# Two transformer layers: windowed attention with quantized FFN, linear attention with experts

A Trainium2 kernel in raw Bass, and a series of changes to it. Each change is traced through the code, then its result is given.

The kernel runs eight batches through two layers as a two-stage pipeline: iteration t does the windowed attention of batch t and, for batch t - 1, the quantized FFN, the linear attention and the mixture of experts. Each engine has its own instruction stream over B + 1 iterations; SyncE moves data, TensorE fills the eight PSUM banks A, O, F and MB, and ScalarE, VectorE and GpSimd empty banks or do elementwise work. Ordering is by hand: instructions raise named semaphores, and `have(eng, name, b, k)` waits for `b * n + k + 1`, or for the full count of batch b when k is absent. Waits on batch b - 1 protect buffers and banks that are used again, and they are skipped when that batch is negative. A one-time setup in iteration 0, finished by `setup_rows` at t = 1, folds weights and context sums into `AT`, `BV`, `arow`, `brow`, `urow` and `prow`.

## The inputs

The reference program's inputs, by name, type and shape:

~~~text
x: float32 [8, 256, 128]
ctx_1024: float32 [8, 256, 128]
L0_xattn_wq: float32 [128, 128]
L0_xattn_bq: float32 [128]
L0_xattn_wk: float32 [128, 128]
L0_xattn_bk: float32 [128]
L0_xattn_wv: float32 [128, 128]
L0_xattn_bv: float32 [128]
L0_xattn_wo: float32 [128, 128]
L0_xattn_bo: float32 [128]
L0_ffn_w1: float32 [512, 128]
L0_ffn_conv_w: float32 [512, 1, 3]
L0_ffn_conv_b: float32 [512]
L0_ffn_w2: float32 [128, 512]
L1_xattn_Wq: float32 [128, 1024]
L1_xattn_bq: float32 [1024]
L1_xattn_Wk: float32 [128, 1024]
L1_xattn_bk: float32 [1024]
L1_xattn_Wv: float32 [128, 1024]
L1_xattn_bv: float32 [1024]
L1_xattn_Wo: float32 [1024, 128]
L1_xattn_bo: float32 [128]
L1_ffn_gate_kernel: float32 [128, 16]
L1_ffn_gate_bias: float32 [16]
L1_ffn_w_gate: float32 [16, 128, 64]
L1_ffn_w_up: float32 [16, 128, 64]
L1_ffn_w_down: float32 [16, 64, 128]
L1_ffn_sw_gate: float32 [128, 128]
L1_ffn_sw_up: float32 [128, 128]
L1_ffn_sw_down: float32 [128, 128]
~~~

## The kernel

This version passes the check below. Parts that the changes do not touch are left out, as marked.

~~~python
from contextlib import ExitStack
import numpy as np
import concourse.bass as bass
from concourse import mybir
F32 = mybir.dt.float32
BF16 = mybir.dt.bfloat16
ALU = mybir.AluOpType
ACT = mybir.ActivationFunctionType
AX = mybir.AxisListType
P = 128
B, S = 8, 256
T = S // P
H0, D0 = 16, 8
WIN = 64
NB = S // WIN
KEYS = 2 * WIN
QT = 32
KT = WIN + QT
HG = 4
PARTS = 3
COMBOS = [(0, 0), (0, 1), (1, 0), (0, 2), (2, 0), (1, 1)]
ROWS = len(COMBOS) * D0
HC = 4
# ... lines 24 to 26 left out
EC = E * M1 // P
MC = EC + 1
TOPK, GROUPS, TOPG, GSCALE = 4, 4, 2, 2.5
EG = E // GROUPS
LN_EPS, Q_EPS = 1e-5, 1e-5
MAGIC = 1.5 * 2.0 ** 23
MASKED = -1e30
GONE = -1e30
PICKED = -2e30
SCALE0 = float(D0) ** -0.5
SCALE1 = float(D1) ** -0.5
INPUTS = ["x", "ctx", "ctxT", "wq", "bq", "wk", "bk", "wv", "bv", "wo", "bo",
          "w1", "cw", "cb", "w2", "Wq", "bq1", "Wk", "bk1", "Wv", "bv1", "Wo", "bo1",
          "gk", "gb", "mg", "mu", "md"]
COUNT = {"x_in": 16, "ctxT_in": 16, "ctx_in": 16, "qk_rows": 16 * 2 * len(COMBOS), "max_rows": 32, "out_st": 16,
# ... lines 42 to 54 left out
def layers_kernel(nc, a, out):
    ctx = ExitStack()
    with ctx:
        def sb(name, shape, dt=F32):
            return ctx.enter_context(nc.sbuf_tensor(name, shape, dt))
        def ps(name, shape, dt=F32):
            return ctx.enter_context(nc.psum_tensor(name, shape, dt))
        sem = {n: ctx.enter_context(nc.semaphore(n)) for n in COUNT}
        loaded = {n: ctx.enter_context(nc.semaphore("ld_" + n)) for n in ("l0", "ffn", "l1", "moe")}
        s_const = ctx.enter_context(nc.semaphore("s_const"))
        s_setv = ctx.enter_context(nc.semaphore("s_setv"))
        s_setp = ctx.enter_context(nc.semaphore("s_setp"))
        s_seta = ctx.enter_context(nc.semaphore("s_seta"))
        s_gate2 = ctx.enter_context(nc.semaphore("s_gate2"))
        s_rows = ctx.enter_context(nc.semaphore("s_rows"))
        def have(eng, name, b, k=None):
            n = COUNT[name]
            if isinstance(b, int):
                if b >= 0:
                    eng.wait_ge(sem[name], b * n + (n if k is None else k + 1))
            else:
                eng.wait_ge(sem[name], b * n + (n if k is None else k + 1))
        wq, wk, wv, wo = (sb(n, [P, P]) for n in ("wq_s", "wk_s", "wv_s", "wo_s"))
        bq, bk, bv = (sb(n, [P, 1]) for n in ("bq_s", "bk_s", "bv_s"))
# ... lines 79 to 88 left out
        AT, BV = sb("AT", [P, H1, P]), sb("BV", [P, H1, P])
# ... lines 90 to 115 left out
        Q = sb("Q", [ROWS + 2, H0, S], BF16)
        K = sb("K", [ROWS + 2, H0, WIN + S], BF16)
        V = sb("V", [P, NB, H0 // HG, HG, HG * D0])
        mx = sb("mx", [P, H0, T])
        nhl = sb("nhl", [H0 * T, 2, P], BF16)
        PT = sb("PT", [P, 2, H0, WIN])
# ... lines 122 to 138 left out
        G = sb("G", [P, P])
        PG = sb("PG", [P, H1, P])
        uslot = sb("uslot", [H1, P])
        M = sb("M", [P, P])
# ... lines 143 to 160 left out
        A = [ps(f"A{i}", [P, 512]) for i in range(2)]
        O = ps("O", [P, 2, S])
        F = [ps(f"F{i}", [P, 512]) for i in range(2)]
        MB = [ps(f"M{i}", [P, 512]) for i in range(3)]
        block = ctx.enter_context(nc.Block())
        L0_LOADS = [(wq, "wq"), (wk, "wk"), (bq, "bq"), (bk, "bk"), (wv, "wv"), (bv, "bv"), (wo, "wo")]
        FFN_LOADS = [(w1, "w1"), (w2, "w2"), (cw, "cw"), (cb, "cb")]
        L1_LOADS = [(Wq, "Wq"), (Wk, "Wk"), (bq1, "bq1"), (bk1, "bk1"), (Wv, "Wv"), (bv1, "bv1"), (Wo, "Wo")]
        MOE_LOADS = [(gk, "gk"), (mg, "mg"), (mu, "mu"), (md, "md")]
        N_L0 = 16 * (len(L0_LOADS) + 1)
        N_FFN = 16 * len(FFN_LOADS)
        N_L1 = 16 * (len(L1_LOADS) + 2)
        N_MOE = 16 * (len(MOE_LOADS) + 1)
        C_ALL = 36
        SV_WQ = 7 + C1
        SV_BD = SV_WQ + 5
        SV_ROWS = SV_BD + 17
        SV_END = SV_ROWS + 9
        @block.sync
        def _(sp):
            def load_x(b):
                have(sp, "xres", b - 1)
                have(sp, "l1_xn", b - 1)
                sp.dma_start(x_s[:, :, :], a["x"][b].rearrange("(t p) d -> p t d", p=P)).then_inc(sem["x_in"], 16)
            def load_ctxT(b):
                have(sp, "v_ps", b - 1)
                sp.dma_start(ctxT[:, WIN:], a["ctxT"][b]).then_inc(sem["ctxT_in"], 16)
            def load_ctx(b):
                have(sp, "g_ps", b - 1)
                sp.dma_start(ctxn[:, :, :], a["ctx"][b].rearrange("(t p) d -> p t d", p=P)).then_inc(sem["ctx_in"], 16)
            def spread_parts(b):
                have(sp, "parts", b)
                have(sp, "st_ps", b - 1)
                for c, (pq, pk) in enumerate(COMBOS):
                    sp.dma_start(Q[D0 * c:D0 * c + D0, :, :], parts[:, pq, 0, :]).then_inc(sem["qk_rows"], 16)
                    sp.dma_start(K[D0 * c:D0 * c + D0, :, WIN:], parts[:, pk, 1, :]).then_inc(sem["qk_rows"], 16)
            def spread_max(b):
                have(sp, "max_lo", b)
                for part in range(2):
                    sp.dma_start(Q[ROWS + part:ROWS + part + 1, :, :], nhl[:, part, :]).then_inc(sem["max_rows"], 16)
            def store(b):
                have(sp, "out_sb", b)
                sp.dma_start(out[b].rearrange("(t p) d -> p t d", p=P), y[:, :, :]).then_inc(sem["out_st"], 16)
            load_x(0)
            for t_, n in L0_LOADS:
                sp.dma_start(t_[tuple([slice(None)] * len(t_.shape))], a[n]).then_inc(loaded["l0"], 16)
            sp.dma_start(bo[:, :], a["bo"].partition_broadcast(P)).then_inc(loaded["l0"], 16)
            sp.wait_ge(s_const, 1)
            load_ctxT(0)
            load_ctx(0)
            for t_, n in FFN_LOADS:
                sp.dma_start(t_[tuple([slice(None)] * len(t_.shape))], a[n]).then_inc(loaded["ffn"], 16)
            for t_, n in L1_LOADS:
                sp.dma_start(t_[tuple([slice(None)] * len(t_.shape))], a[n]).then_inc(loaded["l1"], 16)
            sp.dma_start(bo1[:, :], a["bo1"].partition_broadcast(P)).then_inc(loaded["l1"], 16)
            sp.dma_start(ctx_all[:, :, :], a["ctxT"].rearrange("b p s -> p b s")).then_inc(loaded["l1"], 16)
            for t_, n in MOE_LOADS:
                sp.dma_start(t_[tuple([slice(None)] * len(t_.shape))], a[n]).then_inc(loaded["moe"], 16)
            sp.dma_start(gb[:, :], a["gb"].partition_broadcast(P)).then_inc(loaded["moe"], 16)
            sp.wait_ge(s_const, C_ALL)
            def regroup():
                sp.wait_ge(s_setv, SV_ROWS + 8)
                for src, dst in ((uflat, urow), (pflat, prow)):
                    for b_ in range(B):
                        sp.dma_start(dst[:, b_, :], src[b_:b_ + 1, :]).then_inc(s_rows, 16)
            def iteration(t, first, last):
                if not last:
                    spread_parts(t)
                    spread_max(t)
                if first:
                    regroup()
                if isinstance(t, int):
                    if t >= 2:
                        store(t - 2)
                    if t + 1 < B:
                        load_x(t + 1)
                        load_ctxT(t + 1)
                    if 1 <= t < B:
                        load_ctx(t)
            for t in range(B + 1):
                iteration(t, t == 0, t == B)
            store(B - 1)
            have(sp, "out_st", B - 1)
        @block.gpsimd
        def _(pool):
            done = [0]
            def step(ins):
                done[0] += 1
                ins.then_inc(s_const, 1)
                pool.wait_ge(s_const, done[0])
            step(pool.memset(ctxT[:, 0:WIN], 0.0))
            for m_ in (ident, identb):
                step(pool.memset(m_[:, :], 0.0))
# ... lines 254 to 283 left out
            for k in range(PARTS):
                m_ = pick[32 * k:32 * k + 32, :, :, :]
                step(pool.affine_select(out=m_, in_=m_, compare_op=ALU.is_equal, fill=0.0, base=0,
                                        pattern=[[-2, EC], [-1, 2], [0, M1]], channel_multiplier=1))
            step(pool.memset(mhalf[:, :], -0.5))
            step(pool.memset(cparts[:, :, :, :], 0.0))
            assert done[0] == C_ALL, done[0]
            def norm(p, b):
                have(pool, p + "_mv", b)
                pool.tensor_scalar(lve[p][:, :], lmv[p][:, :, 1], LN_EPS, None, ALU.add).then_inc(sem[p + "_ve"], 1)
                have(pool, p + "_ve", b)
                have(pool, p + "_xn", b - 1)
                pool.tensor_tensor(lrs[p][:, :], lve[p][:, :], mhalf[:, :], ALU.pow).then_inc(sem[p + "_rs"], 1)
            def residual(b):
                have(pool, "x_in", b)
                have(pool, "x1", b - 1)
                pool.tensor_tensor(xres[:, :, :], x_s[:, :, :], bo[:, None, :].broadcast_to([P, T, P]), ALU.add)\
                    .then_inc(sem["xres"], 1)
# ... lines 302 to 304 left out
                have(pool, "split_r", b)
                have(pool, "qk_rows", b - 1)
                pool.tensor_copy(parts[:, 1, :, :], rem[:, :, :]).then_inc(sem["split_mid"], 1)
                have(pool, "split_mid", b)
                pool.tensor_tensor(parts[:, 2, :, :], rem[:, :, :], parts[:, 1, :, :], ALU.subtract)\
                    .then_inc(sem["parts"], 1)
            def residual2(b):
                have(pool, "x2", b)
                have(pool, "x3", b - 1)
                pool.tensor_tensor(x2res[:, :, :], x2[:, :, :], bo1[:, None, :].broadcast_to([P, T, P]), ALU.add)\
                    .then_inc(sem["x2res"], 1)
            pool.wait_ge(loaded["l0"], N_L0)
            for t in range(B + 1):
                if t < B:
                    norm("l1", t)
                    residual(t)
                    split(t)
                if t >= 1:
                    if t == 1:
                        pool.wait_ge(loaded["l1"], N_L1)
                    norm("l2", t - 1)
                    residual2(t - 1)
                    norm("l3", t - 1)
                    norm("l4", t - 1)
        @block.scalar
        def _(act):
            def evac(dst, src, after, name):
                return nc.scalar.activation(dst, src, ACT.Copy)
            def front(b):
                have(act, "xnT_ps", b)
                have(act, "qk_ps", b - 1)
                nc.scalar.activation(xnT[:, :], A[0][:, 0:S], ACT.Copy).then_inc(sem["xnT_sb"], 1)
                have(act, "qk_ps", b)
                have(act, "qk_rows", b - 1)
                for i, (bias, scale) in enumerate(((bqs, SCALE0), (bk, 1.0))):
                    nc.scalar.activation(qk[:, i, :], A[1][:, S * i:S * i + S], ACT.Identity, bias=bias[:, :],
                                         scale=scale).then_inc(sem["qk_sb"], 1)
                    nc.scalar.activation(parts[:, 0, i, :], A[1][:, S * i:S * i + S], ACT.Identity, bias=bias[:, :],
                                         scale=scale).then_inc(sem["qk_sb"], 1)
            def exps(b):
                for k in range(2 * NB):
                    n = k // 2
                    have(act, "st_ps", b, k)
                    have(act, "pv_ps", b, n - 2) if n >= 2 else have(act, "pv_ps", b - 1, n + 2)
                    nc.scalar.activation(PT[:, n % 2, 8 * (k % 2):8 * (k % 2) + 8, :].rearrange("p h q -> p (h q)"),
                                         A[k % 2][:, :], ACT.Exp).then_inc(sem["probs"], 1)
            def ffn_in(b):
                have(act, "q1T_ps", b)
                have(act, "h_ps", b - 1)
                nc.scalar.activation(q1T[:, :], F[0][:, 0:P].bitcast(BF16), ACT.Copy).then_inc(sem["q1T_sb"], 1)
                have(act, "q1b_ps", b)
                have(act, "h_sb", b - 1)
                nc.scalar.activation(q1b[:, :], F[1][:, 0:S], ACT.Copy).then_inc(sem["q1b_sb"], 1)
            def ffn_mid(b):
                for c in range(HC):
                    have(act, "h_sb", b, c // 2)
                    have(act, "hT_ps", b - 1)
                    have(act, "q2_big", b - 1)
                    nc.scalar.activation(hc[:, c, :], hs[:, c, 1:S + 1], ACT.Identity, bias=cb[:, c:c + 1],
                                         scale=cw[:, c, 1:2]).then_inc(sem["c_mid"], 1)
                have(act, "c_all", b)
                have(act, "q2_int", b - 1)
                nc.scalar.activation(th[:, :, :], hc[:, :, :], ACT.Tanh, scale=0.5).then_inc(sem["th"], 1)
            def ffn_out(b):
                have(act, "q2b_ps", b)
                have(act, "q2_big", b - 1)
                nc.scalar.activation(q2b[:, :], F[0][:, 0:S], ACT.Copy).then_inc(sem["q2b_sb"], 1)
            def gram(b):
                have(act, "g_ps", b)
                have(act, "p_ps", b - 1)
                nc.scalar.activation(G[:, :], MB[0][:, 0:P], ACT.Copy).then_inc(sem["g_sb"], 1)
                for k in range(4):
                    have(act, "p_ps", b, k)
                    have(act, "m_ps", b - 1)
                    nc.scalar.activation(PG[:, 4 * k:4 * k + 4, :].rearrange("p h j -> p (h j)"), MB[1 + k % 2][:, :],
                                         ACT.Copy).then_inc(sem["p_sb"], 1)
            def layer1(b):
                have(act, "x3T_ps", b)
                have(act, "a_ps", b - 1)
                nc.scalar.activation(x3T[:, :], MB[1][:, 0:S], ACT.Copy, bias=1.0).then_inc(sem["x3T_sb"], 1)
                have(act, "x4T_ps", b)
                have(act, "gu_ps", b - 1)
                nc.scalar.activation(x4T[:, :], MB[0][:, 0:S], ACT.Copy).then_inc(sem["x4T_sb"], 1)
                have(act, "lg_ps", b)
                have(act, "gate", b - 1)
                nc.scalar.activation(lth[:, :, :].rearrange("p t e -> p (t e)"), MB[1][:, 0:T * E], ACT.Tanh,
                                     scale=0.5).then_inc(sem["lg_th"], 1)
                have(act, "cT_ps", b)
                have(act, "cb_ps", b - 1)
                nc.scalar.activation(cT[:, :], MB[2][0:96, 0:P].bitcast(BF16), ACT.Copy).then_inc(sem["cT_sb"], 1)
                for c in range(MC):
                    have(act, "gu_ps", b, c)
                    have(act, "m_a", b, c - 2) if c >= 2 else have(act, "m_a", b - 1)
                    nc.scalar.activation(gth[:, c % 2, :], MB[c % 2][:, 0:S], ACT.Tanh, scale=0.5)\
                        .then_inc(sem["g_th"], 1)
            act.wait_ge(loaded["l0"], N_L0)
            nc.scalar.activation(bqs[:, :], bq[:, :], ACT.Copy, scale=SCALE0).then_inc(s_seta, 1)
            act.wait_ge(s_seta, 1)
            def setup():
                for k in range(8):
                    r, odd = k // 2, k % 2
                    act.wait_ge(s_setp, 2 + r)
                    dst = (AT if r < 2 else BV)[:, 8 * (r % 2) + odd:8 * (r % 2) + 8:2, :]
                    nc.scalar.activation(dst, MB[odd][:, :].rearrange("p (h j) -> p h j", j=P), ACT.Copy, scale=SCALE1 if k < 4 else 1.0)\
                        .then_inc(s_seta, 1)
            for t in range(B + 1):
                if t < B:
                    front(t)
                if t == 0:
                    setup()
                if t >= 1:
                    gram(t - 1)
                    ffn_in(t - 1)
                if t < B:
                    exps(t)
                if t >= 1:
                    ffn_mid(t - 1)
                    ffn_out(t - 1)
                    layer1(t - 1)
        @block.tensor
        def _(pe):
            def front(b):
                have(pe, "l1_xn", b)
                have(pe, "x1", b - 1)
                for t in range(T):
                    last = pe.transpose(A[0][:, P * t:P * t + P], xn["l1"][:, t, :], ident[:, :])
                last.then_inc(sem["xnT_ps"], 1)
                have(pe, "xnT_sb", b)
                have(pe, "ctxT_in", b)
                have(pe, "probs", b - 1)
                pe.matmul(A[1][:, 0:S], wq[:, :], xnT[:, :], start=True, stop=True)
                pe.matmul(A[1][:, S:2 * S], wk[:, :], ctxT[:, WIN:], start=True, stop=True).then_inc(sem["qk_ps"], 1)
                for n in range(NB):
                    last = pe.matmul(A[0][:, P * n:P * n + P], ctxT[:, WIN * n:WIN * n + KEYS], wv[:, :],
                                     start=True, stop=True)
                last.then_inc(sem["v_ps"], 1)
            def row_scores(b):
                have(pe, "qk_rows", b)
                for k in range(8):
# ... lines 444 to 447 left out
                    elif k == 1:
                        have(pe, "v_sb", b)
                    else:
                        have(pe, "rowmax", b, k - 2)
                    pe.matmul(bank[:, 0:HG * KT], identb[:, :], mask_s[:, t:t + 1, :].broadcast_to([P, HG, KT]),
                              start=True, stop=False, skip_group_check=True)
                    for h in range(HG):
                        for j in range(P // QT):
                            q0 = P * t + QT * j
                            last = pe.matmul(bank[QT * j:QT * j + QT, KT * h:KT * h + KT],
                                             Q[0:ROWS, HG * hg + h, q0:q0 + QT], K[0:ROWS, HG * hg + h, q0:q0 + KT],
                                             start=False, stop=(h == HG - 1), skip_group_check=True)
                    last.then_inc(sem["s_ps"], 1)
            def max_rows(b):
                have(pe, "rowmax", b)
                pe.transpose(A[1][0:H0 * T, 0:P], mx[:, :, :].rearrange("p h t -> p (h t)"), ident[:, :])\
                    .then_inc(sem["maxT_ps"], 1)
            def key_scores(b, k):
                n, half = k // 2, k % 2
                if k == 0:
                    have(pe, "max_rows", b)
                if k == 1:
                    have(pe, "max_lo", b)
                if k >= 2:
                    have(pe, "probs", b, k - 2)
                bank = A[k % 2]
                pe.matmul(bank[:, :], identb[:, :], mask_t[:, min(n, 1):min(n, 1) + 1, :].broadcast_to([P, 8, WIN]),
                          start=True, stop=False, skip_group_check=True)
                for h in range(8):
                    last = pe.matmul(bank[:, WIN * h:WIN * h + WIN], K[:, 8 * half + h, WIN * n:WIN * n + KEYS],
                                     Q[:, 8 * half + h, WIN * n:WIN * n + WIN], start=False, stop=(h == 7),
                                     skip_group_check=True)
                last.then_inc(sem["st_ps"], 1)
            def values(b, n):
# ... lines 482 to 485 left out
                for what in range(2):
                    for h in range(HG):
                        for g in range(H0 // HG):
                            w = V[:, n, g, h, :] if what == 0 else denom[:, h, :]
                            last = pe.matmul(O[32 * g:32 * g + 32, what, WIN * n:WIN * n + WIN], w,
                                             PT[:, n % 2, HG * g + h, :], start=(h == 0), stop=(h == HG - 1),
                                             skip_group_check=True)
                last.then_inc(sem["pv_ps"], 1)
            def out_proj(b):
                have(pe, "o_sb", b)
                have(pe, "probs", b)
                for t in range(T):
                    last = pe.matmul(A[0][:, P * t:P * t + P], oT[:, P * t:P * t + P], wo[:, :], start=True, stop=True)
                last.then_inc(sem["op_ps"], 1)
            def ffn_in(b):
                have(pe, "q1_int", b)
                have(pe, "q2b_sb", b - 1)
                for t in range(T):
                    last = pe.transpose(F[0][:, 0:P].bitcast(BF16)[:, P * t:P * t + P], int1[:, t, :], identb[:, :])
                last.then_inc(sem["q1T_ps"], 1)
                have(pe, "q1_inv", b)
                have(pe, "x2", b - 1)
                for t in range(T):
                    last = pe.matmul(F[1][:, P * t:P * t + P], iv1[:, t:t + 1].broadcast_to([P, P]), ident[:, :],
                                     start=True, stop=True)
                last.then_inc(sem["q1b_ps"], 1)
# ... lines 512 to 521 left out
            def ffn_turn(b):
                have(pe, "silu", b)
                for t in range(T):
                    have(pe, "h_sb", b, t)
                    for c in range(HC):
                        last = pe.transpose(F[t][:, P * c:P * c + P], hc[:, c, P * t:P * t + P], ident[:, :])
                    last.then_inc(sem["hT_ps"], 1)
# ... lines 529 to 535 left out
            def ffn_down(b):
                have(pe, "q2_int", b)
                have(pe, "q2_max", b)
                for t in range(T):
                    for c in range(HC):
                        last = pe.matmul(F[1][:, P * t:P * t + P], int2[:, c, P * t:P * t + P], w2q[:, P * c:P * c + P],
                                         start=(c == 0), stop=(c == HC - 1), skip_group_check=True)
                last.then_inc(sem["f_ps"], 1)
            def gram(b):
                have(pe, "ctx_in", b)
                have(pe, "g_th", b - 1)
                have(pe, "out_sb", b - 1)
                have(pe, "m_b", b - 1)
                for t in range(T):
                    last = pe.matmul(MB[0][:, 0:P], ctxn[:, t, :], ctxn[:, t, :], start=(t == 0), stop=(t == T - 1))
                last.then_inc(sem["g_ps"], 1)
                have(pe, "g_sb", b)
                for k in range(4):
                    if k >= 2:
                        have(pe, "p_sb", b, k - 2)
                    else:
                        have(pe, "out_sb", b - 1)
                        have(pe, "m_c", b - 1)
                    pe.matmul(MB[1 + k % 2][:, :], G[:, :], BV[:, 4 * k:4 * k + 4, :], start=True, stop=True)\
                        .then_inc(sem["p_ps"], 1)
            def mix(b):
                have(pe, "p_sb", b)
                have(pe, "u_slot", b)
                for h in range(H1):
                    pe.matmul(MB[0][:, 0:P], AT[:, h, :], PG[:, h, :], start=(h == 0), stop=False)
                pe.matmul(MB[0][:, 0:P], uslot[:, :], brow[:, :], start=False, stop=False)
                pe.matmul(MB[0][:, 0:P], arow[:, :], prow[:, b, :], start=False, stop=True).then_inc(sem["m_ps"], 1)
            def attend(b):
                have(pe, "l3_xn", b)
                have(pe, "m_sb", b)
                for t in range(T):
                    last = pe.transpose(MB[1][:, P * t:P * t + P], xn["l3"][:, t, :], ident[:, :])
                last.then_inc(sem["x3T_ps"], 1)
                have(pe, "x3T_sb", b)
                for t in range(T):
                    last = pe.matmul(MB[2][:, P * t:P * t + P], x3T[:, P * t:P * t + P], M[:, :], start=True, stop=True)
                last.then_inc(sem["a_ps"], 1)
            def route(b):
# ... lines 579 to 583 left out
                for t in range(T):
                    last = pe.matmul(MB[1][:, E * t:E * t + E], x4T[:, P * t:P * t + P], gk[:, :], start=True, stop=True)
                last.then_inc(sem["lg_ps"], 1)
            def gate_up(b, c):
                if c == 1:
                    have(pe, "lg_th", b)
                if c >= 2:
                    have(pe, "m_b", b, c - 2)
                pe.matmul(MB[c % 2][:, 0:S], mg[:, c, :], x4T[:, :], start=True, stop=True)
                pe.matmul(MB[c % 2][:, S:2 * S], mu[:, c, :], x4T[:, :], start=True, stop=True)\
                    .then_inc(sem["gu_ps"], 1)
            def combine(b, k):
                if k == 0:
                    have(pe, "gate", b)
                    for t in range(T):
                        last = pe.transpose(MB[2][0:96, 0:P].bitcast(BF16)[:, P * t:P * t + P],
                                            cparts[:, t, :, :].rearrange("p k e -> p (k e)"), identb[:, :])
                    last.then_inc(sem["cT_ps"], 1)
                    have(pe, "cT_sb", b)
                else:
                    have(pe, "m_c", b, 2 * k - 1)
                for i in range(2):
                    last = pe.matmul(MB[2][:, S * i:S * i + S], pick[:, 2 * k + i, :, :].rearrange("p a m -> p (a m)"),
                                     cT[:, :], start=True, stop=True)
                last.then_inc(sem["cb_ps"], 1)
            def down(b):
                have(pe, "m_c", b)
                for t in range(T):
                    for c in range(MC):
                        if t == 0:
                            if c == EC:
                                have(pe, "m_b", b)
                        last = pe.matmul(MB[1][:, P * t:P * t + P], inter[:, c, P * t:P * t + P], md[:, c, :],
                                         start=(c == 0), stop=(c == MC - 1))
                last.then_inc(sem["y_ps"], 1)
            pe.wait_ge(s_const, C_ALL)
            pe.wait_ge(loaded["l0"], N_L0)
            def setup():
                pe.wait_ge(s_setv, 2)
                pe.matmul(F[0][:, 0:2], ones[:, :], wabs[:, :], start=True, stop=True).then_inc(s_setp, 1)
                pe.wait_ge(loaded["l1"], N_L1)
                pe.wait_ge(s_setv, SV_WQ)
                for k in range(4):
                    lhs, rhs = (Wk, Wq) if k < 2 else (Wv, Wo)
                    if k >= 1:
                        pe.wait_ge(s_seta, 1 + 2 * k)
                    for i in range(4):
                        c = 4 * (k % 2) + i
                        for odd in range(2):
                            p0 = D1 * odd
                            last = pe.matmul(MB[odd][:, P * i:P * i + P], lhs[p0:p0 + D1, c, :], rhs[p0:p0 + D1, c, :],
                                             start=True, stop=True, skip_group_check=True)
                    last.then_inc(s_setp, 1)
                pe.wait_ge(s_setv, SV_BD)
                for i, (d_, w_) in enumerate(((bkd, Wq), (bvd, Wo))):
                    for c in range(C1):
                        last = pe.matmul(MB[2][0:H1, P * i:P * i + P], d_[:, c, :], w_[:, c, :], start=(c == 0),
                                         stop=(c == C1 - 1))
                last.then_inc(s_setp, 1)
                pe.wait_ge(s_seta, 9)
                for k in range(8):
                    src = AT if k < 4 else BV
                    bank = MB[k % 2]
                    if k >= 2:
                        pe.wait_ge(s_setv, SV_ROWS + k - 1)
                    pe.matmul(bank[0:B, :], csum[:, :], src[:, 4 * (k % 4):4 * (k % 4) + 4, :], start=True, stop=True)\
                        .then_inc(s_setp, 1)
                pe.wait_ge(s_setv, SV_ROWS + 8)
            for t in range(B + 1):
                if t < B:
                    front(t)
                if t == 0:
                    setup()
                if t < B:
                    row_scores(t)
                if t >= 1:
                    gram(t - 1)
                if t < B:
                    max_rows(t)
                if t >= 1:
                    mix(t - 1)
                    ffn_in(t - 1)
                    ffn_up(t - 1)
                if t < B:
                    for k in range(2):
                        key_scores(t, k)
                    for n in range(NB):
                        if n + 1 < NB:
                            key_scores(t, 2 * n + 2)
                            key_scores(t, 2 * n + 3)
                        values(t, n)
                if t >= 1:
                    ffn_turn(t - 1)
                if t < B:
                    out_proj(t)
                if t >= 1:
                    ffn_scale(t - 1)
                    ffn_down(t - 1)
                    attend(t - 1)
                    route(t - 1)
                    gate_up(t - 1, 0)
                    gate_up(t - 1, 1)
                    combine(t - 1, 0)
                    for c in range(2, MC):
                        gate_up(t - 1, c)
                        if c % 2 == 1 and c // 2 < EC // 2:
                            combine(t - 1, c // 2)
                    down(t - 1)
        @block.vector
        def _(dve):
            v = nc.vector
            setv = [0]
            def step(ins):
                setv[0] += 1
                ins.then_inc(s_setv, 1)
            def norm_stats(p, src, b):
                for t in range(T):
                    v.bn_stats(lst[p][:, t, :], src[:, t, :]).then_inc(sem[p + "_st"], 1)
                for t in range(T):
                    have(dve, p + "_st", b, t)
                    v.bn_aggr(lmv[p][:, t, :], lst[p][:, t, :]).then_inc(sem[p + "_mv"], 1)
# ... lines 705 to 709 left out
            def front(b):
                have(dve, "x_in", b)
                norm_stats("l1", x_s, b)
                have(dve, "xnT_ps", b - 1)
                norm_apply("l1", x_s, b)
            def values_in(b):
                have(dve, "v_ps", b)
# ... lines 717 to 744 left out
            def add1(b):
                have(dve, "op_ps", b)
                have(dve, "xres", b)
                have(dve, "x2", b - 1)
                v.tensor_tensor(x1[:, :, :], A[0][:, 0:S].rearrange("p (t d) -> p t d", t=T), xres[:, :, :], ALU.add)\
                    .then_inc(sem["x1"], 1)
            def ffn_quant(b):
# ... lines 752 to 754 left out
                have(dve, "l2_xn", b)
                v.tensor_reduce(am1[:, :], xn["l2"][:, :, :], AX.X, ALU.max, apply_absolute_value=True)\
                    .then_inc(sem["q1_max"], 1)
                have(dve, "q1_max", b)
# ... lines 759 to 789 left out
            def ffn_silu(b):
                have(dve, "th", b)
                v.scalar_tensor_tensor(out=hc[:, :, :], in0=th[:, :, :], scalar=1.0, in1=hc[:, :, :], op0=ALU.add,
                                       op1=ALU.mult).then_inc(sem["silu"], 1)
# ... lines 794 to 822 left out
            def mix_in(b):
                have(dve, "m_ps", b - 1)
                v.tensor_copy(uslot[:, :], urow[:, b, :]).then_inc(sem["u_slot"], 1)
            def mix_out(b):
                have(dve, "m_ps", b)
                have(dve, "a_ps", b - 1)
                v.tensor_copy(M[:, :], MB[0][:, 0:P]).then_inc(sem["m_sb"], 1)
            def attend(b):
                have(dve, "x2", b)
                norm_stats("l3", x2, b)
                norm_apply("l3", x2, b)
                have(dve, "a_ps", b)
                have(dve, "x2res", b)
                v.tensor_tensor(x3[:, :, :], MB[2][:, 0:S].rearrange("p (t d) -> p t d", t=T), x2res[:, :, :], ALU.add)\
                    .then_inc(sem["x3"], 1)
                have(dve, "x3", b)
                norm_stats("l4", x3, b)
                norm_apply("l4", x3, b)
            def route(b):
                n = [0]
                def link(ins, wait=True):
                    ins.then_inc(sem["gate"], 1)
                    n[0] += 1
                    if wait and n[0] < COUNT["gate"]:
                        have(dve, "gate", b, n[0] - 1)
                have(dve, "lg_th", b)
# ... lines 849 to 896 left out
            def experts(b):
                have(dve, "y_ps", b - 1)
                for c in range(MC):
# ... lines 900 to 904 left out
                    if c < EC:
                        v.tensor_tensor(gbuf[:, i, :], ga[:, i, :], MB[i][:, S:2 * S], ALU.mult).then_inc(sem["m_b"], 1)
                        have(dve, "m_b", b, c)
                        have(dve, "cb_ps", b, c // 2)
                        v.tensor_tensor(inter[:, c, :], gbuf[:, i, :], MB[2][:, S * i:S * i + S], ALU.mult)\
                            .then_inc(sem["m_c"], 1)
                    else:
                        v.scalar_tensor_tensor(out=inter[:, c, :], in0=ga[:, i, :], scalar=0.5, in1=MB[i][:, S:2 * S],
                                               op0=ALU.mult, op1=ALU.mult).then_inc(sem["m_b"], 1)
            def finish(b):
                have(dve, "y_ps", b)
                have(dve, "out_st", b - 1)
                v.tensor_tensor(y[:, :, :], MB[1][:, 0:S].rearrange("p (t d) -> p t d", t=T), x3[:, :, :], ALU.add)\
                    .then_inc(sem["out_sb"], 1)
            def setup_ffn():
                dve.wait_ge(loaded["ffn"], N_FFN)
                for i, w_ in enumerate((w1, w2)):
                    step(v.tensor_reduce(wabs[:, i:i + 1], w_[:, :], AX.X, ALU.add, apply_absolute_value=True))
            def setup_l1():
                dve.wait_ge(loaded["l1"], N_L1)
                step(v.tensor_reduce(qsum[:, :], Wq[:, :, :], AX.X, ALU.add))
                step(v.memset(bkd[:, :, :], 0.0))
                step(v.memset(bvd[:, :, :], 0.0))
                dve.wait_ge(s_setv, 5)
                step(v.tensor_tensor(qshift[:, :], bq1[:, :], qsum[:, :], ALU.subtract))
                dve.wait_ge(s_setv, 6)
                step(v.tensor_scalar(qsum[:, :], qshift[:, :], 1.0 / P, None, ALU.mult))
                dve.wait_ge(s_setv, 7)
                for c in range(C1):
                    step(v.tensor_scalar(Wq[:, c, :], Wq[:, c, :], qsum[:, c:c + 1], None, ALU.add))
                assert setv[0] == SV_WQ
                for d_, b_ in ((bkd, bk1), (bvd, bv1)):
                    flat = d_[:, :, :].rearrange("p c h -> p (c h)")
                    for half in range(2):
                        rows = slice(D1 * half, D1 * half + D1)
                        step(v.tensor_copy(flat[rows, half:half + (H1 + 2) * (C1 - 1) + 1:H1 + 2], b_[rows, :]))
                step(v.tensor_reduce(csum[:, :], ctx_all[:, :, :], AX.X, ALU.add))
                assert setv[0] == SV_BD
                dve.wait_ge(s_setp, 1)
                step(v.tensor_scalar(wmean[:, :], F[0][:, 0:2], 1.0 / (HC * P * P), Q_EPS, ALU.mult, ALU.max))
                dve.wait_ge(s_setv, setv[0])
                step(v.reciprocal(wrec[:, :], wmean[:, :]))
                dve.wait_ge(s_setv, setv[0])
                for i, w_ in enumerate((w1, w2)):
                    step(v.tensor_scalar(w_[:, :], w_[:, :], wrec[:, i:i + 1], MAGIC, ALU.mult, ALU.add))
                dve.wait_ge(s_setv, setv[0])
                for w_ in (w1, w2):
                    step(v.tensor_scalar(w_[:, :], w_[:, :], MAGIC, 1.0, ALU.subtract, ALU.min))
                dve.wait_ge(s_setv, setv[0])
                for w_, q_ in ((w1, w1q), (w2, w2q)):
                    step(v.tensor_scalar(q_[:, :], w_[:, :], -1.0, None, ALU.max))
                step(v.memset(hs[:, :, 0:1], 0.0))
                step(v.memset(hs[:, :, S + 1:S + 2], 0.0))
                for r_ in (gsum, emask, repg, repe):
                    step(v.memset(r_[:, :, :], GONE))
                dve.wait_ge(s_setp, 6)
                step(v.tensor_scalar(arow[:, :], MB[2][0:H1, 0:P], SCALE1, None, ALU.mult))
                step(v.tensor_copy(brow[:, :], MB[2][0:H1, P:2 * P]))
                step(v.tensor_scalar(brow_n[:, :], MB[2][0:H1, P:2 * P], float(S), None, ALU.mult))
                assert setv[0] == SV_ROWS, setv[0]
                for k in range(8):
                    dve.wait_ge(s_setp, 7 + k)
                    step(v.tensor_copy((uflat if k < 4 else pflat)[:, 4 * P * (k % 4):4 * P * (k % 4) + 4 * P],
                                       MB[k % 2][0:B, :]))
            def setup_rows():
                dve.wait_ge(s_rows, 16 * 2 * B)
                dve.wait_ge(s_setv, setv[0])
                step(v.tensor_tensor(prow[:, :, :], prow[:, :, :], brow_n[:, None, :].broadcast_to([H1, B, P]), ALU.add))
                dve.wait_ge(s_setv, setv[0])
                assert setv[0] == SV_END
            for t in range(B + 1):
                if t < B:
                    front(t)
                    values_in(t)
                if t == 0:
                    setup_ffn()
                    setup_l1()
                    dve.wait_ge(s_const, C_ALL)
                if t == 1:
                    setup_rows()
                if t >= 1:
                    mix_in(t - 1)
                if t < B:
                    for k in range(8):
                        row_max(t, k)
                    max_parts(t)
                if t >= 1:
                    ffn_quant(t - 1)
                    mix_out(t - 1)
                    ffn_conv(t - 1)
                    ffn_silu(t - 1)
                if t < B:
                    attn_out(t)
                    if t == 0:
                        add1(t)
                if t >= 1:
                    ffn_quant2(t - 1)
                    ffn_round2(t - 1)
                    add2(t - 1)
                    if t < B:
                        add1(t)
                    attend(t - 1)
                    if t == 1:
                        dve.wait_ge(loaded["moe"], N_MOE)
                    route(t - 1)
                    experts(t - 1)
                    finish(t - 1)
def _layout(inp):
    f = {k: np.asarray(v) for k, v in inp.items()}
    def tr(w):
        return w.reshape(H0, D0, -1).transpose(1, 0, 2).reshape(P, -1)
    def chunks(w):
        return w.reshape(-1, P, w.shape[-1]).transpose(1, 0, 2)
    def wide(e, sh):
        return np.concatenate([e.transpose(1, 0, 2).reshape(P, E * M1), sh], axis=1).reshape(P, MC, P)
    return {
        "x": f["x"], "ctx": f["ctx_1024"], "ctxT": f["ctx_1024"].transpose(0, 2, 1),
        "wq": tr(f["L0_xattn_wq"]).T, "bq": tr(f["L0_xattn_bq"][:, None]),
        "wk": tr(f["L0_xattn_wk"]).T, "bk": tr(f["L0_xattn_bk"][:, None]),
        "wv": f["L0_xattn_wv"].T, "bv": f["L0_xattn_bv"][:, None], "wo": f["L0_xattn_wo"].T, "bo": f["L0_xattn_bo"],
# ... lines 1025 to 1035 left out
def kernel(**inputs):
    import concourse.bacc as bacc
    from concourse.bass_utils import run_bass_kernel_spmd
    nc = bacc.Bacc("TRN2", target_bir_lowering=False, num_devices=1)
    laid = _layout(inputs)
    arrays, a = {}, {}
    for name in INPUTS:
        arr = np.ascontiguousarray(laid[name])
        arrays["in_" + name] = arr
        a[name] = nc.dram_tensor("in_" + name, arr.shape, mybir.dt.from_np(arr.dtype), kind="ExternalInput").ap()
    out = nc.dram_tensor("out", (B, S, P), F32, kind="ExternalOutput").ap()
# ... lines 1047 to 1050 left out
~~~

## The check

Each version is built for the chip and then run in the instruction-level simulator with its race detector on. The run must end, and the outputs must be finite and agree with the reference within bounds. A version can fail by a data race (a PSUM bank conflict among them), a semaphore race, a deadlock, NaN or inf, wrong values, a read of memory that it has not written, or a refusal by the build. The simulator fills memory that was never written with NaN and refuses most reads of bytes that still belong to an earlier tile.

## Change 1, to the kernel above

This one passes the check and is taken as given; some later changes start from it.

~~~diff
--- before.py
+++ after.py
@@ -611,8 +611,7 @@
                 for t in range(T):
                     for c in range(MC):
                         if t == 0:
-                            if c == EC:
-                                have(pe, "m_b", b)
+                            have(pe, "m_c", b, c) if c < EC else have(pe, "m_b", b)
                         last = pe.matmul(MB[1][:, P * t:P * t + P], inter[:, c, P * t:P * t + P], md[:, c, :],
                                          start=(c == 0), stop=(c == MC - 1))
                 last.then_inc(sem["y_ps"], 1)
~~~

## Change 2, on top of change 1

~~~diff
--- before.py
+++ after.py
@@ -418,6 +418,8 @@
                 if t < B:
                     exps(t)
                 if t >= 1:
+                    gram(t - 1)
+                    ffn_in(t - 1)
                     ffn_mid(t - 1)
                     ffn_out(t - 1)
                     layer1(t - 1)
@@ -607,7 +609,6 @@
                                      cT[:, :], start=True, stop=True)
                 last.then_inc(sem["cb_ps"], 1)
             def down(b):
-                have(pe, "m_c", b)
                 for t in range(T):
                     for c in range(MC):
                         if t == 0:
~~~

ScalarE gets a second call of `gram(t - 1)` and `ffn_in(t - 1)` after `exps(t)`, and `down` loses its opening wait on the full `m_c` count. Two things are to be checked: whether `g_sb`, `p_sb`, `q1T_sb` and `q1b_sb` rise per batch by exactly the counts their waiters assume, and whether all reads of the gate and up products in `MB[1]` precede the first matmul of `down`.

One `gram(b)` raises `g_sb` once and `p_sb` four times; one `ffn_in(b)` raises `q1T_sb` and `q1b_sb` once each. Two calls give 2, 8, 2 and 2, so the 8 that `mix(1)` asks of `p_sb` is reached by batch 0 alone. Those counts mislead batch 1; the repeated copy already breaks at t = 1.

TensorE issues `mix(0)` into `MB[0]` before `key_scores(1, 7)`, the last thing `exps(1)` awaits. VectorE's `mix_out(0)` then copies `MB[0][:, 0:P]` into `M` and raises `m_sb`. ScalarE's second `gram(0)` reads the same `MB[0][:, 0:P]` on `g_ps` ≥ 1, long true, and its `have(act, "p_ps", b - 1)` is void. Neither wait concerns `mix_out(0)`, so both engines can read one bank together. The Trainium skill's PSUM page counts that pair as a collision.

`down(0)` can also write `MB[1]` before the last odd chunk's Tanh has read it. That comes later: `attend(0)`, ahead of `down(0)`, needs `x3T_sb` from `layer1(0)`, behind the second `gram(0)` on ScalarE.

Verdict: it fails with a data race.

Result: the version failed with a data race.

~~~text
PsumBankConflict: PSUM bank conflict (core 0): Activation READ(M0) and the earlier DVE READ(M0) both use PSUM bank 5, partitions 0-31, and nothing orders them: the earlier instruction is DVE instruction #106 and engine Activation is only synchronized with DVE instructions through #105. Two engines may not access one 2048-byte PSUM bank within the same 32-partition quadrant at the same time, reads included and whether or not their bytes overlap (here partitions 0-127 on DVE and 0-127 on Activation): the bank is one single-ported RAM per partition and the hardware does not arbitrate. On trn2 the NEFF runs to completion and NRT reports TRAINIUM_NC_ERROR_TYPE_PSUM_COLLISION (NRT_EXEC_COMPLETED_WITH_ERR, code 1004), a colliding read can return corrupted data and a colliding Activation or DVE write is mostly dropped; measured for every pairing of a PE write, an Activation read or write and a DVE read or write in one block, clean across quadrants and across banks. Order the two with a semaphore wait, or put them on different banks. (neuron-cc's scheduler fences such pairs, in a pass concourse does not run; Tile serializes the accesses to each PSUM bank.)
[cut]
~~~

## Change 3, to the kernel above

~~~diff
--- before.py
+++ after.py
@@ -407,20 +407,25 @@
                     dst = (AT if r < 2 else BV)[:, 8 * (r % 2) + odd:8 * (r % 2) + 8:2, :]
                     nc.scalar.activation(dst, MB[odd][:, :].rearrange("p (h j) -> p h j", j=P), ACT.Copy, scale=SCALE1 if k < 4 else 1.0)\
                         .then_inc(s_seta, 1)
-            for t in range(B + 1):
-                if t < B:
+            def iteration(t, stage1=True, stage2=True, first=False):
+                if stage1:
                     front(t)
-                if t == 0:
+                if first:
                     setup()
-                if t >= 1:
+                if stage2:
                     gram(t - 1)
                     ffn_in(t - 1)
-                if t < B:
+                if stage1:
                     exps(t)
-                if t >= 1:
+                if stage2:
                     ffn_mid(t - 1)
                     ffn_out(t - 1)
                     layer1(t - 1)
+            iteration(0, stage2=False, first=True)
+            iteration(1)
+            with act.Fori(2, B) as t:
+                iteration(t)
+            iteration(B, stage1=False)
         @block.tensor
         def _(pe):
             def front(b):
~~~

The ScalarE batch loop becomes a function called for iterations 0, 1 and `B`, with a `Fori` loop over register `t` for those between. Two things are to be checked: whether each `have` threshold computed from the register, including those for `b - 1`, equals its unrolled value, and whether the peeled and looped calls keep the original order, with `setup()` directly after `front(0)` and each stage run once per batch.

`have` uses one formula, `b * n + (n if k is None else k + 1)`, for integers and registers; the integer branch only adds the guard `b >= 0`. In `act.Fori(2, B)` t is 2 to 7. Stage 2 gets b = t - 1, so its waits for `b - 1` name t - 2, at least 0, and need no guard. As a sample, t = 2 with n = 0 in `exps` waits for `pv_ps` of batch 1 at index 2: 4 + 3 = 7 increments, which is `values(1, 2)`, the last reader of `PT[:, 0]` in that batch. ScalarE's operands in the loop are indexed by the Python values `i`, `k`, `n` and `c`, never by the register.

`iteration(0, stage2=False, first=True)` emits `front(0)`, `setup()`, `exps(0)`. `iteration(1)` and the loop emit `front(t)`, `gram`, `ffn_in`, `exps(t)`, `ffn_mid`, `ffn_out`, `layer1`, the unrolled order. `iteration(B, stage1=False)` emits stage 2 for batch 7. Stage 1 covers batches 0 to 7 once, as 1 + 1 + 6 calls, and stage 2 covers 0 to 7 as 1 + 6 + 1.

Verdict: it passes the check.

Result: the version passed the check.

## Change 4, on top of change 1

~~~diff
--- before.py
+++ after.py
@@ -979,8 +979,6 @@
                     setup_ffn()
                     setup_l1()
                     dve.wait_ge(s_const, C_ALL)
-                if t == 1:
-                    setup_rows()
                 if t >= 1:
                     mix_in(t - 1)
                 if t < B:
~~~

VectorE's call of `setup_rows()` at `t == 1` is removed, and with it the wait on `s_rows` and the addition of `brow_n` into `prow`. Two things are to be checked: whether the `regroup` transfers into `urow` and `prow` are ordered before `mix_in` and `mix` read those buffers, and whether `prow[:, b, :]` holds the sum that the last matmul of `mix` requires.

In SyncE's iteration 0, `regroup()` issues the transfers into `urow` and `prow` ahead of `load_x(1)`. That load has 128 partitions, so by the Trainium skill's page "DMA: Bandwidth & Descriptors" it runs on all 16 engines, and each engine's increment lands after that engine's earlier writes. VectorE's `front(1)` waits for `x_in` ≥ 32 before `mix_in(0)`, and `mix(0)` waits for `u_slot` from `mix_in(0)`. Both buffers are filled before they are read.

`prow` has to hold, per head, the projected values summed over the S keys: `csum` against `BV`, plus S times the projected value bias. `pflat` carries only the first part. The second is `brow_n`, which is `MB[2][0:H1, P:2 * P]` times `float(S)` = 256, and the removed call added it.

The last matmul of `mix` multiplies `arow` by `prow[:, b, :]`, so `M` lacks 256 times the `arow`–`brow` product in all 8 batches. The `uslot` matmul supplies the context-key term, a different one. `attend` multiplies by this `M`, and `x3` and `out` are wrong.

Verdict: it gives wrong values.

Result: the version gave wrong values.

~~~text
output 0 (8, 256, 128): relative error 2.749e-02 (under 2e-2 is asked for); farthest at (1, 207, 54): -5.485971450805664 for -1.9825530052185059
~~~
